# A change to a kernel

A Trainium2 kernel in raw Bass. Each change is traced through the code before it is run; then its result is given, and at the end why.

## The inputs

From the reference program:

~~~python
kernel_name = 'mk_sandwich_d1_jaxref_r8_8b87e7'
~~~

The reference program's inputs, by name, type and shape:

~~~text
L0_attn_hidden_states: float32 [2, 512, 512]
L0_attn_Wq_a: float32 [512, 192]
L0_attn_q_a_ln_w: float32 [192]
L0_attn_Wq_b: float32 [192, 6144]
L0_attn_Wkv_a: float32 [512, 128]
L0_attn_kv_a_ln_w: float32 [64]
L0_attn_Wkv_b: float32 [64, 8192]
L0_attn_Wo: float32 [4096, 512]
L0_ffn_w1q: float32 [1376, 128]
L0_ffn_a1: float32 [2, 512]
L0_ffn_b1: float32 [1376, 2]
L0_ffn_w3q: float32 [1376, 128]
L0_ffn_a3: float32 [2, 512]
L0_ffn_b3: float32 [1376, 2]
L0_ffn_w2q: float32 [512, 344]
L0_ffn_a2: float32 [2, 1376]
L0_ffn_b2: float32 [512, 2]
~~~

## The kernel

This version passes the check below. Parts that the changes do not touch are left out, as marked.

~~~python
import concourse.bass as bass
from concourse import mybir
import numpy as np
F32 = mybir.dt.float32
F32R = mybir.dt.float32r
ALU = mybir.AluOpType
ACT = mybir.ActivationFunctionType
AX = mybir.AxisListType
P = 128
BATCH, SEQ, D = 2, 512, 512
TOK = BATCH * SEQ
TB = TOK // P
QB = SEQ // P
DC = D // P
H, PAIRS = 32, 16
# ... lines 16 to 19 left out
SCALE = float(NOPE + ROPE) ** -0.5
# ... lines 21 to 25 left out
UNITS = 2 * QB
PU = BATCH * UNITS
HID, RANK = 1376, 2
# ... lines 29 to 33 left out
SV_COLS = 2 * RKV + 2 * D
# ... lines 35 to 38 left out
class Map:
    def __init__(self, nc, start, end):
        self.nc, self.at, self.end = nc, start, end
    def take(self, name, shape, dt=F32):
        t = self.nc.alloc_sbuf_tensor_at(name, shape, dt, offset=self.at)
        self.at += (4 * int(np.prod(shape[1:])) + 31) // 32 * 32
        assert self.at <= self.end, (name, self.at, self.end)
        return t
def build(nc, x_d, wa_d, lnw_d, cst_d, kcs_d, sq_d, sv_d, w13_d, bs_d, a13_d, a2_d, w2_d, b2_d, out_d):
    wvo_d = nc.dram_tensor("wvo_scratch", [PAIRS, P, D], F32, kind="Internal").ap()
    top = nc.sbuf_usable_end // 32 * 32
    start = (nc.sbuf_base + 63) // 64 * 64
    keep = Map(nc, start, top)
    ident = keep.take("ident", [P, P])
    keep_eps = keep.take("eps", [P, 8])
    cst = keep.take("cst", [P, 3 * SEQ + 8])
    ot = keep.take("ot", [P, TB, PAIRS, P])
    late = keep.at
# ... lines 57 to 61 left out
    att = Map(nc, late, top)
# ... lines 63 to 79 left out
    rb = att.take("rb", [P, QB, 2, RKV])
    rsb = att.take("rsb", [P, SEQ])
    vs = att.take("vs", [P, D])
    att.at += 32
    pt = att.take("pt", [P, 2, 2, QB, SEQ])
# ... lines 85 to 87 left out
    fir = Map(nc, start + 4 * P + 32 + CST_BYTES, late)
    xa = fir.take("xa", [P, TB, D])
    xn = fir.take("xn", [P, TB, D])
    xt_hi = fir.take("xt_hi", [P, 4, DC, P], F32R)
    xt_lo = fir.take("xt_lo", [P, 4, DC, P], F32R)
    qn = fir.take("qn", [P, TB, 2 * P])
    fi2 = Map(nc, att.at, top)
    wa = fi2.take("wa", [P, DC, LAT])
    wa_hi = fi2.take("wa_hi", [P, DC, LAT], F32R)
    wa_lo = fi2.take("wa_lo", [P, DC, LAT], F32R)
    lnw = fi2.take("lnw", [P, RQ + RKV])
    kcs = fi2.take("kcs", [P, QB, 2, ROPE])
    kra = fi2.take("kra", [P, TB, ROPE])
    krb = fi2.take("krb", [P, TB, ROPE])
    sqj = fi2.take("sqj", [P, 2, RQ])
    st1 = fi2.take("st1", [P, TB, 16])
    pro = Map(nc, late, top - 4 * 2 * PAIRS * D)
    wv_raw = pro.take("wv_raw", [P, 3, 2, D])
    o_s = pro.take("o_s", [P, 2, 2, PAIRS // 2, P], F32R)
# ... lines 107 to 119 stand in the diff
    w13_hi = ffn.take("w13_hi", [P, 2, HID], F32R)
    w13_lo = ffn.take("w13_lo", [P, 2, HID], F32R)
    bs_s = ffn.take("bs_s", [96, HID], F32R)
    xf_hi = ffn.take("xf_hi", [P, TOK], F32R)
    xf_lo = ffn.take("xf_lo", [P, TOK], F32R)
    b2 = ffn.take("b2", [P, D])
    a2 = ffn.take("a2", [P, RT, FOLD, 32])
    b2_s = ffn.take("b2_s", [P, D], F32R)
    l2 = ffn.take("l2", [P, 2, SEQ], F32R)
    sg = ffn.take("sg", [P, 2, SEQ])
    ff2 = Map(nc, top - 4 * 2 * PAIRS * D, top)
# ... lines 131 to 133 left out
    fs_lo = ff2.take("fs_lo", [P, 2, RT, SEQ], F32R)
    ff3 = Map(nc, late, late + 28 * 1024)
    wd = ff3.take("wd", [P, RT, D])
    wd_hi = ff3.take("wd_hi", [P, RT, D], F32R)
    wd_lo = ff3.take("wd_lo", [P, RT, D], F32R)
    z2 = ff3.take("z2", [P, 2, D])
# ... lines 140 to 147 stand in the diff
        return t % 2 if t else 6
    def sems(phase, words):
        return Semaphores((n, nc.alloc_semaphore(f"{phase}_{n}")) for n in words.split())
    f = sems("first", """eps_set table_set stats_made_raw ident_zero ident_made wa_in lnw_in cst_in kcs_in stats_made std_made rstd_made xn_made
        x_turned xt_hi_made xt_split wa_hi_made wa_split lat_made squares_summed std_rms_made rstd_rms_made
        qn_made krot_parts kvn_made qk_turned qk_hi_made qk_split""")
    x_in = [nc.alloc_semaphore(f"x_in{t}") for t in range(TB)]
    a = sems("attention", """sq_in sv_in wq_made wq_hi_made wq_split q_made q_rotated pe_added qt_hi_made qt_split
# ... lines 156 to 162 stand in the diff
        out_sent0 out_sent1""")
    xb = x_d.rearrange("b (t p) d -> (b t) p d", p=P)
    ob = out_d.rearrange("b (t p) d -> (b t) p d", p=P)
    block = nc.Block()
    with block:
        @block.sync
        def _(sp):
            sp.dma_start(xa[:, 0, :], xb[0]).then_inc(x_in[0], 16)
            sp.dma_start(wa[:, :, :], wa_d).then_inc(f.wa_in, 16)
            for t in range(1, 4):
                sp.dma_start(xa[:, t, :], xb[t]).then_inc(x_in[t], 16)
            sp.dma_start(lnw[:, :], lnw_d).then_inc(f.lnw_in, 16)
            sp.dma_start(kcs[:, :, :, :], kcs_d).then_inc(f.kcs_in, 16)
            sp.dma_start(sq[:, :], sq_d[0]).then_inc(a.sq_in, 16)
            for t in range(4, TB):
                sp.dma_start(xa[:, t, :], xb[t]).then_inc(x_in[t], 16)
            sp.dma_start(cst[:, :], cst_d).then_inc(f.cst_in, 16)
            sp.dma_start(sv[:, :], sv_d[0]).then_inc(a.sv_in, 16)
            with nc.sync.Fori(0, PAIRS - 1) as p:
                sp.wait_ge(a.wq_split, p + 1)
                sp.dma_start(sq[:, :], sq_d[bass.ds(p + 1, 1)].rearrange("a p n -> p (a n)")).then_inc(a.sq_in, 16)
                sp.wait_ge(a.wvo_made, p + 1)
                sp.dma_start(sv[:, :], sv_d[bass.ds(p + 1, 1)].rearrange("a p n -> p (a n)")).then_inc(a.sv_in, 16)
                sp.wait_ge(a.wvo_moved, p + 1)
                sp.dma_start(wvo_d[bass.ds(p, 1)].rearrange("a p n -> p (a n)"), vs[:, :]).then_inc(a.wvo_out, 16)
            sp.wait_ge(a.q_made, 4 * PAIRS)
            for k in range(PAIRS // 2):
                if k == 4:
                    sp.wait_ge(a.wvo_moved, PAIRS)
                    sp.dma_start(wvo_d[PAIRS - 1], vs[:, :]).then_inc(a.wvo_out, 16)
                if k >= 3:
                    sp.wait_ge(c.wv_split, 2 * (k - 2))
                if k == PAIRS // 2 - 1:
                    sp.wait_ge(a.wvo_out, 16 * PAIRS)
                sp.dma_start(wv_raw[:, k % 3, :, :], wvo_d[2 * k:2 * k + 2].rearrange("a p n -> p a n"))\
# ... lines 198 to 210 stand in the diff
            for sent in (g.out_sent0, g.out_sent1):
                sp.wait_ge(sent, 16 * (TB // 2))
        @block.gpsimd
        def _(pool):
            nc.gpsimd.memset(ident[:, :], 0.0).then_inc(f.ident_zero, 1)
            pool.wait_ge(f.ident_zero, 1)
            nc.gpsimd.affine_select(out=ident[:, :], in_=ident[:, :], compare_op=ALU.not_equal, fill=1.0,
                                    base=0, pattern=[[-1, P]], channel_multiplier=1).then_inc(f.ident_made, 1)
            for k in range(DC):
                pool.wait_ge(f.wa_hi_made, k + 1)
                nc.gpsimd.tensor_tensor(wa_lo[:, k, :], wa[:, k, :], wa_hi[:, k, :].bitcast(F32), ALU.subtract)\
                  .then_inc(f.wa_split, 1)
            def add_rotated(gi, h, spread_before=None):
# ... lines 224 to 226 left out
                nc.gpsimd.tensor_tensor(qrot[RKV:P, h, :], qrot[RKV:P, h, :], qswp[RKV:P, h, :], ALU.add)\
                  .then_inc(a.pe_added, 1)
            def spread(m, added, first=False):
# ... lines 230 to 234 left out
                nc.gpsimd.tensor_copy(rb[:, :, :, :],
                                      rinv.rearrange("p (h i) -> p i h", h=2).unsqueeze(3).to_broadcast([P, QB, 2, RKV]))\
# ... lines 237 to 243 left out
                        add_rotated(4 * p + 4 + h, h, 2 * p + 1 if h == 0 else None)
                spread(2 * p + 1, 4 * p + (4 if last else 6))
            for h in range(2):
                add_rotated(h, h)
            body(0, first=True)
# ... lines 249 to 254 stand in the diff
                    for k in range(1, FOLD):
                        pool.wait_ge(g.gu_made, 12 * hf + 4 * r + k + 1)
                        if (hf, r, k) != (0, 0, 1):
                            pool.wait_ge(g.fold_added, 3 * (3 * hf + r) + k - 1)
                        at = lambda q: (12 * hf + 4 * r + q) % 8
                        nc.gpsimd.tensor_tensor(fs[0:n, hf, r, :], gu[0:n, at(0), :] if k == 1 else fs[0:n, hf, r, :],
                                                gu[0:n, at(k), :], ALU.add).then_inc(g.fold_added, 1)
        @block.scalar
        def _(act):
            def lat_view(t):
                return bank[2 + t % 2]
            def weights_hi(w, first=False):
# ... lines 267 to 271 left out
                nc.scalar.activation(w1_hi[:, :, 0:RKV], pv[:, 0], ACT.Copy)
                nc.scalar.activation(w1_hi[:, :, RKV:P], rv[:, 0], ACT.Copy)
                nc.scalar.activation(w2[:, :, 0:RKV], pv[:, 1], ACT.Copy)
                nc.scalar.activation(w2[:, :, RKV:P], rv[:, 1], ACT.Copy).then_inc(a.wq_hi_made, 1)
            def query_hi(gi, b, h, s_done=None):
# ... lines 277 to 279 left out
                nc.scalar.activation(qt_hi[:, b, h, :], qrot[:, h, :], ACT.Copy).then_inc(a.qt_hi_made, 1)
            def exponent(U, k, s_first=False, old=None):
                n = P * (k % QB + 1)
# ... lines 283 to 287 left out
                nc.scalar.activation(pr[:, k % 4, 0:n], ss[:, k % 2, 0:n], ACT.Exp, bias=negmax[:, k % 8:k % 8 + 1],
                                     scale=-1.0, accum_out=rsum[:, k:k + 1]).then_inc(a.exp_made, 1)
            def move_p(U, k, old=None):
                i, h, b = k % QB, k // QB % 2, k // UNITS
# ... lines 292 to 294 left out
                nc.scalar.activation(pt[:, b, h, 0:i + 1, i * P:(i + 1) * P],
                                     bank[2 + k % 2][:, 0:(i + 1) * P].rearrange("p (j q) -> p j q", q=P),
                                     ACT.Copy).then_inc(a.p_moved, 1)
            def move_r(m, first=False):
# ... lines 299 to 301 left out
                nc.scalar.activation(rsb[:, :], bank[XB][:, :], ACT.Copy).then_inc(a.r_moved, 1)
            def split_weights(q):
                act.wait_ge((c.wv_in0, c.wv_in1, c.wv_in2)[q // 2 % 3], 16 * (q // 6 + 1))
                nc.scalar.activation(wv[:, slot(q), 0, :], wv_raw[:, q // 2 % 3, q % 2, :], ACT.Copy)\
                  .then_inc(c.wv_hi_made, 1)
            def split_output(t, hh):
                if t:
                    act.wait_ge(c.o_used, 2 * t + hh - 1)
                if hh:
                    act.wait_ge(a.o_scaled, 2 * PAIRS - (1 if t < QB else 0))
# ... lines 312 to 318 stand in the diff
                                     scale=cst[0:96, 3 * SEQ + 1:3 * SEQ + 2]).then_inc(c.lp_hi_made, 1)
            def second_deviation(u):
                act.wait_ge(c.dve_step, 7 * u + 7)
# ... lines 322 to 330 stand in the diff
                    if last and k == 6:
                        split_output(0, 0)
                    if last and k in (13, 14):
                        if k == 13:
                            act.wait_ge(a.o_made, 2 * PAIRS - 1)
# ... lines 336 to 344 left out
                    if k in (2, 4):
                        h = (k - 2) // 2
                        query_hi(4 * p + 2 + h, 1, h, None if first else PU * (p - 1) + UNITS + QB * (h + 1))
                    if k in (10, 12) and not last:
                        h = (k - 10) // 2
                        query_hi(4 * p + 4 + h, 0, h, PU * p + QB * (h + 1))
# ... lines 351 to 354 left out
                    if k == 9:
# ... lines 356 to 358 left out
                        nc.scalar.activation(vs[:, :], bank[XB][:, :], ACT.Copy).then_inc(a.wvo_moved, 1)
# ... lines 360 to 365 left out
            for t in range(TB + 4):
                if 0 <= t - 3 < TB:
                    u = t - 3
                    act.wait_ge(f.lat_made, u + 1)
                    nc.scalar.activation(sqj[:, 0, :], lat_view(u)[:, 0:RQ], ACT.Square, scale=RQ ** -0.5,
                                         accum_out=st1[:, u, 10:11]).then_inc(f.squares_summed, 1)
                    nc.scalar.activation(sqj[:, 1, 0:RKV], lat_view(u)[:, RQ:RQ + RKV], ACT.Square, scale=RKV ** -0.5,
                                         accum_out=st1[:, u, 11:12]).then_inc(f.squares_summed, 1)
# ... lines 374 to 376 left out
                if 0 <= t - 1 < TB:
# ... lines 378 to 381 left out
                    nc.scalar.activation(xt_hi[:, u % 4, :, :], bank[u % 2][:, :].rearrange("p (c n) -> p c n", c=DC),
                                         ACT.Copy).then_inc(f.xt_hi_made, 1)
                if 0 <= t - 4 < TB:
# ... lines 385 to 387 left out
                    nc.scalar.activation(ql_hi[:, :, u * P:(u + 1) * P],
                                         tq[:, 0:2 * P].rearrange("p (c n) -> p c n", c=2), ACT.Copy)
                    nc.scalar.activation(kt_hi[:, u * P:(u + 1) * P], tq[:, 2 * P:3 * P], ACT.Copy)\
                      .then_inc(f.qk_hi_made, 1)
                if t == 0:
                    act.wait_ge(f.wa_in, 16)
                    for k in range(DC):
                        nc.scalar.activation(wa_hi[:, k, :], wa[:, k, :], ACT.Copy).then_inc(f.wa_hi_made, 1)
# ... lines 396 to 411 left out
            split_output(0, 1)
            move_r(2 * PAIRS - 1)
            for q in range(10, PAIRS):
                if q == 10:
                    act.wait_ge(a.o_made, 2 * PAIRS)
                if q == 14:
                    act.wait_ge(a.o_scaled, 2 * PAIRS)
                split_weights(q)
# ... lines 420 to 451 stand in the diff
            def down_hi(hf, r):
                n = RROWS[r]
                act.wait_ge(g.fold_added, 3 * (3 * hf + r + 1))
                nc.scalar.activation(fs_hi[0:n, hf, r, :], fs[0:n, hf, r, :], ACT.Copy).then_inc(g.fs_hi_made, 1)
            def lora_down_hi(hf):
                act.wait_ge(g.la_made, RT * (hf + 1))
                nc.scalar.activation(l2[:, hf, :], bank[3][:, :], ACT.Copy, scale=LORA_SCALE).then_inc(g.l2_hi_made, 1)
            for hf in range(2):
                for n in range(12):
                    G, rows = 12 * hf + n, RROWS[n // FOLD]
                    act.wait_ge(g.gate_made, G + 1)
                    if G >= 2:
                        act.wait_ge(g.gu_made, G - 1)
                    nc.scalar.activation(sg[0:rows, G % 2, :], bank[5 + G % 2][0:rows, :], ACT.Silu)\
# ... lines 466 to 471 stand in the diff
                    if G == 5:
                        lora_hi(TB - 1)
                        nc.scalar.activation(xf_hi[:, SEQ:TOK], xft[:, SEQ:TOK], ACT.Copy).then_inc(g.xf_hi_made, 1)
                    if G == 5:
                        act.wait_ge(g.wd_in, 16)
                        nc.scalar.activation(wd_hi[:, :, :], wd[:, :, :], ACT.Copy).then_inc(g.wd_hi_made, 1)
                    if n in (7, 11):
                        down_hi(hf, n // FOLD - 1)
                    if G == 13:
                        down_hi(0, RT - 1)
                    if G == 14:
                        lora_down_hi(0)
                    if G == 7:
                        act.wait_ge(g.b2_in, 16)
                        nc.scalar.activation(b2_s[:, :], b2[:, :], ACT.Copy).then_inc(g.b2_hi_made, 1)
            down_hi(1, RT - 1)
            lora_down_hi(1)
            for t in range(TB):
# ... lines 490 to 493 left out
                nc.scalar.activation(z2[:, t % 2, :], bank[YB[t % 3]][:, :], ACT.Identity, scale=st3[:, t % 2, 9:10],
                                     bias=st3[:, t % 2, 10:11]).then_inc(g.z_made, 1)
        @block.vector
        def _(dve):
            def weights_lo(w):
# ... lines 499 to 501 left out
                for cols, src in ((slice(0, RKV), pv), (slice(RKV, P), rv)):
                    nc.vector.tensor_tensor(w1_lo[:, :, cols], src[:, 0], w1_hi[:, :, cols].bitcast(F32), ALU.subtract)
                    last = nc.vector.tensor_tensor(w2[64:P, :, cols], src[64:P, 1], w2[64:P, :, cols].bitcast(F32),
                                                   ALU.subtract)
                last.then_inc(a.wq_split, 1)
            def rotate_swapped(gi, h, first=False):
# ... lines 508 to 511 left out
                nc.vector.tensor_tensor(qswp[64:96, h, :], G[96:128, :], sin1[96:128, :], ALU.mult)
                nc.vector.tensor_tensor(qswp[96:128, h, :], G[64:96, :], sin1[64:96, :], ALU.mult)
            def rotate_own(gi, h, first=False):
                if not first:
                    dve.wait_ge(a.qt_split, gi - 1)
                nc.vector.tensor_tensor(qrot[:, h, :], bank[6 + h][:, :], cos1, ALU.mult).then_inc(a.q_rotated, 1)
            def query_lo(gi, b, h):
                dve.wait_ge(a.qt_hi_made, gi + 1)
                nc.vector.tensor_tensor(qt_lo[:, b, h, :], qrot[:, h, :], qt_hi[:, b, h, :].bitcast(F32), ALU.subtract)\
                  .then_inc(a.qt_split, 1)
            def mask_and_max(U, k, first=False):
                n = P * (k % QB + 1)
# ... lines 524 to 527 left out
                nc.vector.tensor_tensor_reduce(out=ss[:, k % 2, 0:n], in0=bank[k % 2][:, 0:n], in1=mask[:, SEQ - n:SEQ],
                                               scale=-SCALE, scalar=3.4e38, op0=ALU.add, op1=ALU.min,
                                               accum_out=negmax[:, k % 8:k % 8 + 1]).then_inc(a.s_masked, 1)
# ... lines 531 to 535 left out
            def scale_o(m, p, b):
                dve.wait_ge(a.r_moved, m + 1)
                dve.wait_ge(a.o_made, m + 1)
                nc.vector.tensor_tensor(ot[:, b * QB:(b + 1) * QB, bass.ds(p, 1), :].rearrange("p t a n -> p t (a n)"),
                                        bank[4][:, :].rearrange("p (t n) -> p t n", t=QB),
                                        rsb[:, :].rearrange("p (t n) -> p t n", t=QB), ALU.mult).then_inc(a.o_scaled, 1)
            def split_weights(q):
# ... lines 543 to 549 left out
                nc.vector.tensor_tensor(wv[:, slot(q), 1, :], raw, wv[:, slot(q), 0, :].bitcast(F32), ALU.subtract)\
                  .then_inc(c.wv_split, 1)
            def split_output(t, hh):
                dve.wait_ge(c.o_hi_made, 2 * t + hh + 1)
                nc.vector.tensor_tensor(o_s[:, hh, 1, :, :], ot[:, t, 8 * hh:8 * hh + 8, :],
                                        o_s[:, hh, 0, :, :].bitcast(F32), ALU.subtract).then_inc(c.o_split, 1)
            def lora_lo(u):
                dve.wait_ge(c.lp_hi_made, u + 1)
                for k, l in enumerate((lg, lu)):
                    last = nc.vector.scalar_tensor_tensor(l[64:96, u * P:(u + 1) * P], bank[4][64:96, 0:P],
                                                          cst[64:96, 3 * SEQ + k:3 * SEQ + k + 1],
                                                          l[64:96, u * P:(u + 1) * P].bitcast(F32),
                                                          ALU.mult, ALU.subtract)
                last.then_inc(c.lp_split, 1)
            def body(p, first=False, last=False):
                for k in range(PU):
# ... lines 566 to 568 left out
                    if last and k == 7:
                        split_output(0, 0)
# ... lines 571 to 605 left out
            def normalise(t):
# ... lines 607 to 609 left out
                nc.vector.tensor_scalar(xn[:, t, :], xa[:, t, :], st1[:, t, 6:7], st1[:, t, 9:10],
                                        ALU.subtract, ALU.mult).then_inc(f.xn_made, 1)
            moments(0)
            for t in range(TB + 4):
                if 0 <= t - 2 < TB:
                    u = t - 2
                    dve.wait_ge(f.xt_hi_made, u + 1)
                    nc.vector.tensor_tensor(xt_lo[:, u % 4, :, :], bank[u % 2][:, :].rearrange("p (c n) -> p c n", c=DC),
                                            xt_hi[:, u % 4, :, :].bitcast(F32), ALU.subtract).then_inc(f.xt_split, 1)
                if 0 <= t - 3 < TB:
                    u = t - 3
                    lat, q = bank[2 + u % 2], u % QB
# ... lines 622 to 626 left out
                    nc.vector.tensor_tensor(kra[:, u, :], lat[:, RQ + RKV:LAT], kcs[:, q, 0, :], ALU.mult)\
                      .then_inc(f.krot_parts, 1)
                    nc.vector.tensor_tensor(krb[:, u, 0:HR], lat[:, LAT - HR:LAT], kcs[:, q, 1, 0:HR], ALU.mult)\
                      .then_inc(f.krot_parts, 1)
                    nc.vector.tensor_tensor(krb[:, u, HR:ROPE], lat[:, RQ + RKV:LAT - HR], kcs[:, q, 1, HR:ROPE],
                                            ALU.mult).then_inc(f.krot_parts, 1)
                    dve.wait_ge(f.rstd_rms_made, u + 1)
                    rq, rc = st1[:, u, 14:15], st1[:, u, 15:16]
                    nc.vector.scalar_tensor_tensor(qn[:, u, 0:RQ], lat[:, 0:RQ], rq, lnw[:, 0:RQ], ALU.mult, ALU.mult)
                    nc.vector.scalar_tensor_tensor(qn[:, u, RQ:2 * P], lat[:, P:RQ], rq, lnw[:, P:RQ], ALU.mult, ALU.mult)\
                      .then_inc(f.qn_made, 1)
                    nc.vector.scalar_tensor_tensor(kvn[:, u, 0:RKV], lat[:, RQ:RQ + RKV], rc, lnw[:, RQ:RQ + RKV],
                                                   ALU.mult, ALU.mult)
                    dve.wait_ge(f.krot_parts, 3 * (u + 1))
                    nc.vector.tensor_tensor(kvn[:, u, RKV:P], kra[:, u, :], krb[:, u, :], ALU.add).then_inc(f.kvn_made, 1)
# ... lines 642 to 647 left out
                if 0 <= t - 4 < TB:
# ... lines 649 to 651 left out
                    nc.vector.tensor_tensor(ql_lo[:, :, u * P:(u + 1) * P],
                                            tq[:, 0:2 * P].rearrange("p (c n) -> p c n", c=2),
                                            ql_hi[:, :, u * P:(u + 1) * P].bitcast(F32), ALU.subtract)
                    nc.vector.tensor_tensor(kt_lo[:, u * P:(u + 1) * P], tq[:, 2 * P:3 * P],
                                            kt_hi[:, u * P:(u + 1) * P].bitcast(F32), ALU.subtract)\
# ... lines 657 to 673 left out
            split_output(0, 1)
# ... lines 675 to 683 left out
            def normalise_sum(u):
                dve.wait_ge(c.std2_made, u + 1)
                nc.vector.reciprocal(st2[:, 11:12], st2[:, 8:9]).then_inc(c.rstd2_made, 1)
                dve.wait_ge(c.rstd2_made, u + 1)
                nc.vector.tensor_scalar(xn2[:, :], x1[:, u, :], st2[:, 6:7], st2[:, 11:12],
                                        ALU.subtract, ALU.mult).then_inc(c.xn2_made, 1)
                dve.wait_ge(c.xn2_made, u + 1)
                if u:
# ... lines 692 to 707 stand in the diff
                    step(nc.vector.reciprocal(st2[:, 9:10], st2[:, 8:9]), c.dve_step)
                    step(nc.vector.tensor_scalar(st2[:, 10:11], st2[:, 6:7], st2[:, 9:10], -1.0, ALU.mult, ALU.mult),
                         c.dve_step)
                    dve.wait_ge(c.z_made, u + 1)
                    if u == 0:
                        dve.wait_ge(c.x1_in, 16)
                    step(nc.vector.tensor_tensor(x1[:, u, :], x1[:, u, :], xn2[:, :], ALU.add), c.dve_step)
# ... lines 715 to 722 stand in the diff
                                            ALU.subtract).then_inc(g.w_split, 1)
                if t == 6:
                    dve.wait_ge(g.bs_hi_made, 1)
                    nc.vector.tensor_tensor(bs_s[32:64, :], bs[32:64, :], bs_s[32:64, :].bitcast(F32), ALU.subtract)\
                      .then_inc(g.bs_split, 1)
                    dve.wait_ge(g.xf_hi_made, 1)
                    nc.vector.tensor_tensor(xf_lo[:, 0:SEQ], xft[:, 0:SEQ], xf_hi[:, 0:SEQ].bitcast(F32), ALU.subtract)\
                      .then_inc(g.xf_split, 1)
            def down_lo(hf, r):
                n = RROWS[r]
                dve.wait_ge(g.fs_hi_made, 3 * hf + r + 1)
                nc.vector.tensor_tensor(fs_lo[0:n, hf, r, :], fs[0:n, hf, r, :], fs_hi[0:n, hf, r, :].bitcast(F32),
                                        ALU.subtract).then_inc(g.fs_split, 1)
            def lora_down_lo(hf):
                dve.wait_ge(g.l2_hi_made, hf + 1)
                nc.vector.scalar_tensor_tensor(l2[:, hf, :], bank[3][:, :], cst[:, 3 * SEQ + 2:3 * SEQ + 3],
                                               l2[:, hf, :].bitcast(F32), ALU.mult, ALU.subtract).then_inc(g.l2_split, 1)
            for hf in range(2):
                for n in range(12):
# ... lines 742 to 747 left out
                    nc.vector.tensor_tensor(gu[0:rows, G % 8, :], bank[(7, 2)[G % 2]][0:rows, :], sg[0:rows, G % 2, :],
                                            ALU.mult).then_inc(g.gu_made, 1)
                    if G == 1:
                        normalise_sum(TB - 1)
                        lora_lo(TB - 2)
                    if G == 5:
                        lora_lo(TB - 1)
                        dve.wait_ge(g.xf_hi_made, 2)
                        nc.vector.tensor_tensor(xf_lo[:, SEQ:TOK], xft[:, SEQ:TOK], xf_hi[:, SEQ:TOK].bitcast(F32),
                                                ALU.subtract).then_inc(g.xf_split, 1)
                    if G == 6:
                        dve.wait_ge(g.wd_hi_made, 1)
                        nc.vector.tensor_tensor(wd_lo[:, :, :], wd[:, :, :], wd_hi[:, :, :].bitcast(F32), ALU.subtract)\
                          .then_inc(g.wd_split, 1)
                    if G == 8:
                        dve.wait_ge(g.b2_hi_made, 1)
                        nc.vector.scalar_tensor_tensor(b2[:, :], b2[:, :], cst[:, 3 * SEQ + 3:3 * SEQ + 4],
                                                       b2_s[:, :].bitcast(F32), ALU.mult, ALU.subtract)\
                          .then_inc(g.b2_lo_made, 1)
                        dve.wait_ge(g.b2_lo_made, 1)
                        nc.vector.tensor_scalar(b2_s[:, :], b2[:, :], cst[:, 3 * SEQ + 4:3 * SEQ + 5], None, ALU.mult)\
# ... lines 769 to 780 left out
            for t in range(TB + 1):
# ... lines 782 to 787 left out
                if t:
                    u = t - 1
                    dve.wait_ge(g.z_made, u + 1)
                    if u >= 2:
                        dve.wait_ge((g.out_sent0, g.out_sent1)[u % 2], 16 * (u // 2))
                    nc.vector.tensor_tensor(yo[:, u % 2, :], x1[:, u, :], z2[:, u % 2, :], ALU.add).then_inc(g.out_made, 1)
                if t < TB:
# ... lines 795 to 797 left out
                    nc.vector.tensor_scalar(st[:, 10:11], st[:, 6:7], st[:, 9:10], -1.0, ALU.mult, ALU.mult)\
                      .then_inc(g.shift_made, 1)
        @block.tensor
        def _(pe):
# ... lines 802 to 813 left out
            def query(gi, b, h, w=None, first=False):
# ... lines 815 to 818 left out
                out, tok = bank[6 + h][:, :], slice(b * SEQ, (b + 1) * SEQ)
# ... lines 820 to 822 left out
            def scores(U, k, gi, first=False):
                i, h, b = k % QB, k // QB % 2, k // UNITS
# ... lines 825 to 828 left out
                keys = slice(b * SEQ, b * SEQ + (i + 1) * P)
                three(bank[k % 2][:, 0:(i + 1) * P], qt_hi[:, b, h, i * P:(i + 1) * P], qt_lo[:, b, h, i * P:(i + 1) * P],
                      kt_hi[:, keys], kt_lo[:, keys], True, True).then_inc(a.s_made, 1)
            def turn_p(U, k, first=False):
# ... lines 833 to 835 left out
                for j in range(k % QB + 1):
                    last = nc.tensor.transpose(bank[2 + k % 2][:, j * P:(j + 1) * P], pr[:, k % 4, j * P:(j + 1) * P],
                                               ident[:, :])
                last.then_inc(a.p_turned, 1)
            def output(m, b, js, first=False):
# ... lines 841 to 844 left out
                for j in js:
                    for h in range(2):
                        last = nc.tensor.matmul(bank[4][RKV * h:RKV * (h + 1), j * P:SEQ], kvn[:, QB * b + j, 0:RKV],
                                                pt[:, b, h, j, j * P:SEQ], start=(j == 0), stop=(j == QB - 1),
                                                skip_group_check=True)
                if QB - 1 in js:
                    last.then_inc(a.o_made, 1)
            def turn_r(m):
                pe.wait_ge(a.rb_made, m + 1)
                for i in range(QB):
                    last = nc.tensor.transpose(bank[XB][:, i * P:(i + 1) * P], rb[:, i, :, :].rearrange("p h n -> p (h n)"),
                                               ident[:, :])
                last.then_inc(a.r_made, 1)
            def absorb_output(p):
                pe.wait_ge(a.sv_in, 16 * (p + 1))
                for h in range(2):
                    last = nc.tensor.matmul(bank[XB][RKV * h:RKV * (h + 1), :], sv[:, h * RKV:(h + 1) * RKV],
# ... lines 862 to 868 stand in the diff
                    q = 8 * hh + k
                    if t == 0:
                        pe.wait_ge(c.wv_split, q + 1)
                    last = three(bank[product(t)][:, :], o_s[:, hh, 0, k, :], o_s[:, hh, 1, k, :],
                                 wv[:, slot(q), 0, :], wv[:, slot(q), 1, :], q == 0, q == PAIRS - 1)
                if PAIRS // 2 - 1 in ks:
                    last.then_inc(c.o_used, 1)
            def body(p, first=False, last=False):
                for k in range(PU):
                    n = k + 2
                    if n < PU:
                        scores(PU * p + n, n, 4 * p + n // QB)
# ... lines 881 to 925 left out
            for t in range(TB + 4):
                if 0 <= t - 1 < TB:
# ... lines 928 to 931 left out
                    for k in range(DC):
                        last = nc.tensor.transpose(bank[u % 2][:, k * P:(k + 1) * P], xn[:, u, k * P:(k + 1) * P],
                                                   ident[:, :])
                    last.then_inc(f.x_turned, 1)
                if 0 <= t - 4 < TB:
# ... lines 937 to 944 left out
                    nc.tensor.transpose(tq[:, 0:P], qn[:, u, 0:P], ident[:, :])
                    nc.tensor.transpose(tq[:, P:2 * P], qn[:, u, P:2 * P], ident[:, :])
                    nc.tensor.transpose(tq[:, 2 * P:3 * P], kvn[:, u, :], ident[:, :]).then_inc(f.qk_turned, 1)
                if t == 2:
                    absorb_query(0)
                if t == TB:
                    pe.wait_ge(f.qk_split, QB)
                    for h in range(2):
                        query(h, 0, h, 0 if h == 0 else None, first=True)
                if 0 <= t - 2 < TB:
# ... lines 955 to 958 left out
                    for k in range(DC):
                        if u == 0:
                            pe.wait_ge(f.wa_split, k + 1)
                        last = three(bank[2 + u % 2][:, 0:LAT], xt_hi[:, u % 4, k, :], xt_lo[:, u % 4, k, :],
                                     wa_hi[:, k, :], wa_lo[:, k, :], k == 0, k == DC - 1)
                    last.then_inc(f.lat_made, 1)
                if t in (TB + 2, TB + 3):
                    scores(t - TB - 2, t - TB - 2, 0, first=True)
            body(0, first=True)
            with nc.tensor.Fori(1, PAIRS - 1) as p:
                body(p)
            body(PAIRS - 1, last=True)
# ... lines 971 to 990 stand in the diff
            project(0, 0, (6, 7))
# ... lines 992 to 1001 stand in the diff
                out = bank[5 + G % 2 if which == 0 else (7, 2)[G % 2]][0:rows, :]
                three(out, w13_hi[:, which, j:j + rows], w13_lo[:, which, j:j + rows], xf_hi[:, tok], xf_lo[:, tok],
                      True, False)
                return nc.tensor.matmul(out, bs_s[:, j:j + rows], (lg, lu)[which][0:96, tok], start=False, stop=True)
            def lora_down(hf, r):
# ... lines 1007 to 1018 left out
            pe.wait_ge(c.lp_split, QB)
            for hf in range(2):
                for n in range(12):
# ... lines 1022 to 1024 left out
                    if G == 12:
                        pe.wait_ge(g.xf_split, 2)
                        pe.wait_ge(c.lp_split, TB)
                    if G >= 2:
                        pe.wait_ge(g.silu_made, G - 1)
                    gate_or_up(0, G, n, hf).then_inc(g.gate_made, 1)
                    if G >= 2:
# ... lines 1032 to 1042 stand in the diff
                        lora_down(0, RT - 1)
            pe.wait_ge(g.wd_split, 1)
            pe.wait_ge(g.b2_split, 1)
            for t in range(TB):
                if t == 1:
                    lora_down(1, RT - 1)
                hf, q = t // QB, t % QB * P
                pe.wait_ge(g.fs_split, 3 * (hf + 1))
                pe.wait_ge(g.l2_split, hf + 1)
                if t >= 3:
                    pe.wait_ge(g.z_made, t - 2)
# ... lines 1054 to 1059 left out
def kernel(**inputs):
    import concourse.bacc as bacc
    from concourse.bass_utils import run_bass_kernel_spmd
    I = {k.removeprefix("L0_"): np.asarray(v) for k, v in inputs.items()}
    x = I["attn_hidden_states"]
    f32 = np.float32
    evens_odds = np.r_[0:ROPE:2, 1:ROPE:2]
    def put(shape, *parts):
        a = np.zeros(shape, f32)
        for at, v in parts:
            a[at] = v
        return a
    wkv_a = np.concatenate([I["attn_Wkv_a"][:, :RKV], I["attn_Wkv_a"][:, RKV:][:, evens_odds]], 1)
    wa = np.concatenate([I["attn_Wq_a"], wkv_a], 1).reshape(DC, P, LAT).transpose(1, 0, 2)
    lnw = np.broadcast_to(np.concatenate([I["attn_q_a_ln_w"], I["attn_kv_a_ln_w"]]), (P, RQ + RKV))
    inv = (1.0 / f32(10000.0) ** (np.arange(0, ROPE, 2, dtype=f32) / f32(ROPE))).astype(f32)
    ang = np.outer(np.arange(SEQ, dtype=f32), inv).astype(f32)
    cos, sin = np.cos(ang).astype(f32), np.sin(ang).astype(f32)
    cst = np.zeros((P, 3 * SEQ + 8), f32)
    cst[:, SEQ - P:SEQ] = np.where(np.arange(P)[None, :] > np.arange(P)[:, None], f32(-BIG), f32(0))
    cst[:64, SEQ:2 * SEQ] = 1
    cst[64:, SEQ:2 * SEQ] = np.concatenate([cos.T, cos.T])
# ... lines 1082 to 1086 left out
    for k in range(FOLD):
        cst[32 * k + RANK:32 * k + 2 * RANK, 3 * SEQ + 2] = LORA_SCALE
        cst[32 * k + 2 * RANK:32 * k + 3 * RANK, 3 * SEQ + 3] = 1
        cst[32 * k:32 * k + 3 * RANK, 3 * SEQ + 4] = [1] * RANK + [-1] * 2 * RANK
    kcs = np.concatenate([cos, cos, -sin, sin], 1).reshape(QB, P, 2, ROPE).transpose(1, 0, 2, 3)
    wq = I["attn_Wq_b"].reshape(RQ, H, NOPE + ROPE)
    wkv = I["attn_Wkv_b"].reshape(RKV, H, NOPE + VD)
    qT = wq[:, :, :NOPE].transpose(1, 2, 0)
    qT = np.concatenate([qT, qT[:, :, P:]], 2).reshape(PAIRS, 2, NOPE, 2 * P).transpose(0, 2, 1, 3)
    kT = wkv[:, :, :NOPE].transpose(1, 2, 0).reshape(PAIRS, 2, NOPE, RKV).transpose(0, 2, 1, 3)
    pe = wq[:, :, NOPE:][:, :, evens_odds].reshape(RQ, PAIRS, 2, ROPE).transpose(1, 0, 2, 3)
    sq = np.concatenate([qT.reshape(PAIRS, P, -1), kT.reshape(PAIRS, P, -1), pe[:, :P].reshape(PAIRS, P, -1),
                         np.concatenate([pe[:, P:], pe[:, P:]], 1).reshape(PAIRS, P, -1)], 2)
    vT = wkv[:, :, NOPE:].transpose(1, 2, 0).reshape(PAIRS, 2, VD, RKV).transpose(0, 2, 1, 3)
    wo = I["attn_Wo"].reshape(PAIRS, 2, VD, D).transpose(0, 2, 1, 3)
    sv = np.concatenate([vT.reshape(PAIRS, P, -1), wo.reshape(PAIRS, P, -1)], 2)
# ... lines 1103 to 1111 stand in the diff
                                  for g in range(3)])
    w2 = put((P, RT, D), *[((slice(0, RROWS[r]), r), I["ffn_w2q"].T[r * P:r * P + RROWS[r]]) for r in range(RT)])
    b2 = put((P, D), *[(slice(32 * k + g * RANK, 32 * k + (g + 1) * RANK), I["ffn_b2"].T)
                       for k in range(FOLD) for g in range(3)])
    nc = bacc.Bacc("TRN2", target_bir_lowering=False, num_devices=1)
    arrays = dict(x=x, wa=wa, lnw=lnw, cst=cst, kcs=kcs, sq=sq, sv=sv, w13=w13, bs=bs, a13=a13, a2=a2, w2=w2, b2=b2)
    arrays = {k: np.ascontiguousarray(v) for k, v in arrays.items()}
# ... lines 1119 to 1123 left out
~~~

## The check

Each version is built for the chip and then run in the instruction-level simulator with its race detector on. The run must end, and the outputs must be finite and agree with the reference within bounds. A version can fail by a data race, a semaphore race, a deadlock, NaN or inf, wrong values, a read of memory that it has not written, or a refusal by the build. The simulator fills memory that was never written with NaN and refuses most reads of bytes that still belong to an earlier tile.

## Change 1, to the kernel above

~~~diff
--- before.py
+++ after.py
@@ -107,13 +107,15 @@
     x1 = pro.take("x1", [P, TB, D])
     xn2 = pro.take("xn2", [P, D])
     fold = pro.take("fold", [P, P])
-    xn2t = pro.take("xn2t", [P, DC, P])
+    lt = pro.take("lt", [P, 96])
     xft = pro.take("xft", [P, TOK])
-    a13 = pro.take("a13", [P, DC, 96])
     lg = pro.take("lg", [P, TOK], F32R)
     lu = pro.take("lu", [P, TOK], F32R)
     w13 = pro.take("w13", [P, 2, HID])
     st2 = pro.take("st2", [P, 16])
+    pr2 = Map(nc, late, late + 4 * 6 * D)
+    a13 = pr2.take("a13", [P, 2 * RANK, D])
+    dot = pr2.take("dot", [P, 2, D])
     wv = Map(nc, top - 4 * 2 * PAIRS * D, top).take("wv", [P, PAIRS, 2, D], F32R)
     bs = nc.alloc_sbuf_tensor_at("bs", [96, HID], F32, offset=start + 4 * P + 32)
     ffn = Map(nc, start + 4 * P + 32 + CST_BYTES, late)
@@ -140,8 +142,6 @@
     yo = ff3.take("yo", [P, 2, D])
     st3 = ff3.take("st3", [P, 2, 16])
     bank = [nc.alloc_psum_tensor(f"bank{i}", [P, 512], F32) for i in range(8)]
-    def turned(u):
-        return 2 if u < TB - 1 else 0
     def slot(q):
         return (15, 14, 13, 12, 11, 10, 5, 4, 3, 2, 9, 8, 7, 6, 1, 0)[q]
     def product(t):
@@ -156,7 +156,7 @@
         s_made s_masked exp_made p_turned p_moved o_made rinv_made rb_made r_made r_moved o_scaled
         wvo_made wvo_moved wvo_out""")
     c = sems("projection", """rstd2_made xn2_made wv_in0 wv_in1 wv_in2 wv_copied wv_hi_made wv_split o_hi_made o_split o_used x1_in w13_in bs_in a13_in
-        dve_step act_step std1_made z_made std2_made fold_made y_turned xt2_moved xf_moved lp_made lp_hi_made lp_split""")
+        dve_step act_step std1_made z_made std2_made fold_made dots_raw dots_made o_lo_made lt_zero y_turned xt2_moved lp_hi_made lp_split""")
     g = sems("forward", """wd_in b2_in a2_in w_hi_made w_split xf_hi_made xf_split bs_hi_made bs_split bs_fixed wd_hi_made wd_split
         gate_made up_made silu_made gu_made la_made fold_added fs_hi_made fs_split l2_hi_made l2_split
         b2_hi_made b2_lo_made b2_split y_made moments_raw moments_made std_made rstd_made shift_made z_made out_made
@@ -198,13 +198,15 @@
                   .then_inc((c.wv_in0, c.wv_in1, c.wv_in2)[k % 3], 16)
             sp.wait_ge(a.o_scaled, 2 * PAIRS)
             sp.dma_start(x1[:, :, :], xb.rearrange("t p d -> p t d")).then_inc(c.x1_in, 16)
+            sp.wait_ge(c.wv_split, PAIRS)
+            sp.dma_start(a13[:, :, :], a13_d).then_inc(c.a13_in, 16)
             sp.dma_start(w13[:, :, :], w13_d).then_inc(c.w13_in, 16)
-            sp.dma_start(a13[:, :, :], a13_d).then_inc(c.a13_in, 16)
             sp.dma_start(bs[:, :], bs_d).then_inc(c.bs_in, 16)
             sp.wait_ge(c.o_used, 2 * TB)
             sp.dma_start(a2[:, :, :, :], a2_d).then_inc(g.a2_in, 16)
+            sp.dma_start(b2[:, :], b2_d).then_inc(g.b2_in, 16)
+            sp.wait_ge(c.dots_made, TB)
             sp.dma_start(wd[:, :, :], w2_d).then_inc(g.wd_in, 16)
-            sp.dma_start(b2[:, :], b2_d).then_inc(g.b2_in, 16)
             for t in range(TB):
                 sp.wait_ge(g.out_made, t + 1)
                 sp.dma_start(ob[t], yo[:, t % 2, :]).then_inc((g.out_sent0, g.out_sent1)[t % 2], 16)
@@ -249,6 +251,11 @@
             with nc.gpsimd.Fori(1, PAIRS - 1) as p:
                 body(p)
             body(PAIRS - 1, last=True)
+            for t in range(1, TB):
+                for hh in range(2):
+                    pool.wait_ge(c.o_hi_made, 2 * t + hh + 1)
+                    nc.gpsimd.tensor_tensor(o_s[:, hh, 1, :, :], ot[:, t, 8 * hh:8 * hh + 8, :],
+                                            o_s[:, hh, 0, :, :].bitcast(F32), ALU.subtract).then_inc(c.o_lo_made, 1)
             for hf in range(2):
                 for r in range(RT):
                     n = RROWS[r]
@@ -312,7 +319,7 @@
                 nc.scalar.activation(o_s[:, hh, 0, :, :], ot[:, t, 8 * hh:8 * hh + 8, :], ACT.Copy)\
                   .then_inc(c.o_hi_made, 1)
             def lora_hi(u):
-                act.wait_ge(c.lp_made, u + 1)
+                act.wait_ge(c.y_turned, u + 1)
                 nc.scalar.activation(lg[0:96, u * P:(u + 1) * P], bank[4][0:96, 0:P], ACT.Copy,
                                      scale=cst[0:96, 3 * SEQ:3 * SEQ + 1])
                 nc.scalar.activation(lu[0:96, u * P:(u + 1) * P], bank[4][0:96, 0:P], ACT.Copy,
@@ -322,9 +329,6 @@
                 nc.scalar.activation(st2[:, 8:9], st2[:, 7:8], ACT.Sqrt, bias=eps_ln).then_inc(c.std2_made, 1)
             def move_turned(u):
                 act.wait_ge(c.y_turned, u + 1)
-                if u:
-                    act.wait_ge(c.lp_made, u)
-                nc.scalar.activation(xn2t[:, :, :], bank[turned(u)][:, :].rearrange("p (c n) -> p c n", c=DC), ACT.Copy)
                 nc.scalar.activation(xft[:, u * P:(u + 1) * P], bank[3][:, 0:P], ACT.Copy).then_inc(c.xt2_moved, 1)
             def body(p, first=False, last=False):
                 for k in range(PU):
@@ -420,32 +424,30 @@
             for t in range(TB + 1):
                 if 0 < t < TB:
                     split_output(t, 1)
-                if 0 <= t - 3 < TB - 2:
-                    lora_hi(t - 3)
-                if 0 <= t - 2 < TB - 1:
-                    u = t - 2
-                    move_turned(u)
                 if 0 <= t - 1 < TB:
                     u = t - 1
                     act.wait_ge(c.dve_step, 7 * u + 2)
                     nc.scalar.activation(st2[:, 8:9], st2[:, 7:8], ACT.Sqrt, bias=eps_ln).then_inc(c.std1_made, 1)
                     act.wait_ge(c.dve_step, 7 * u + 4)
                     if u:
-                        act.wait_ge(c.y_turned, u)
+                        act.wait_ge(c.dots_made, u)
                     nc.scalar.activation(xn2[:, :], bank[product(u)][:, :], ACT.Identity, scale=st2[:, 9:10],
                                          bias=st2[:, 10:11]).then_inc(c.z_made, 1)
                     if t < TB:
                         second_deviation(u)
                 if t + 1 < TB:
                     split_output(t + 1, 0)
+                if 2 <= t < TB:
+                    move_turned(t - 2)
+                    lora_hi(t - 2)
                 if t == 4:
                     act.wait_ge(c.o_used, 6)
-                    act.wait_ge(c.o_split, 6)
+                    act.wait_ge(c.o_lo_made, 4)
                     act.wait_ge(c.w13_in, 16)
                 if t in (4, 5):
                     nc.scalar.activation(w13_hi[:, t - 4, :], w13[:, t - 4, :], ACT.Copy).then_inc(g.w_hi_made, 1)
                 if t == 6:
-                    act.wait_ge(c.o_split, 10)
+                    act.wait_ge(c.o_lo_made, 8)
                     act.wait_ge(c.bs_in, 16)
                     nc.scalar.activation(bs_s[:, :], bs[:, :], ACT.Copy).then_inc(g.bs_hi_made, 1)
                     nc.scalar.activation(xf_hi[:, 0:SEQ], xft[:, 0:SEQ], ACT.Copy).then_inc(g.xf_hi_made, 1)
@@ -466,6 +468,7 @@
                       .then_inc(g.silu_made, 1)
                     if G == 1:
                         second_deviation(TB - 1)
+                        move_turned(TB - 2)
                         lora_hi(TB - 2)
                     if G == 4:
                         move_turned(TB - 1)
@@ -692,16 +695,26 @@
                     dve.wait_ge(c.y_turned, u)
                 nc.vector.tensor_reduce(fold[:, :], xn2[:, :].rearrange("p (c n) -> p n c", c=DC), AX.X, ALU.add)\
                   .then_inc(c.fold_made, 1)
+                if u == 0:
+                    dve.wait_ge(c.a13_in, 16)
+                    dve.wait_ge(c.lt_zero, 1)
+                for j in range(2 * RANK):
+                    if u or j >= 2:
+                        dve.wait_ge(c.dots_raw, 2 * RANK * u + j - 1)
+                    nc.vector.tensor_tensor_reduce(out=dot[:, j % 2, :], in0=xn2[:, :], in1=a13[:, j, :], scale=1.0, scalar=0.0,
+                                                   op0=ALU.mult, op1=ALU.add, accum_out=lt[:, j:j + 1])\
+                      .then_inc(c.dots_raw, 1)
+                dve.wait_ge(c.dots_raw, 2 * RANK * (u + 1))
+                nc.vector.tensor_copy(lt[:, 32:96].rearrange("p (g n) -> p g n", n=32)[:, :, 0:2 * RANK],
+                                      lt[:, 0:2 * RANK].unsqueeze(1).to_broadcast([P, 2, 2 * RANK]))\
+                  .then_inc(c.dots_made, 1)
             for q in range(10, PAIRS):
                 split_weights(q)
+            nc.vector.memset(lt[:, :], 0.0).then_inc(c.lt_zero, 1)
             for t in range(TB + 1):
                 if 0 <= t - 1 < TB:
                     dve.wait_ge(c.o_used, 2 * t)
                     statistics(st2, bank[product(t - 1)][:, :], c.dve_step)
-                if 0 < t < TB:
-                    split_output(t, 1)
-                if 0 <= t - 3 < TB - 2:
-                    lora_lo(t - 3)
                 if 0 <= t - 1 < TB:
                     u = t - 1
                     dve.wait_ge(c.std1_made, u + 1)
@@ -715,8 +728,8 @@
                     statistics(st2, x1[:, u, :], c.dve_step)
                     if t < TB:
                         normalise_sum(u)
-                if t + 1 < TB:
-                    split_output(t + 1, 0)
+                if 2 <= t < TB:
+                    lora_lo(t - 2)
                 if t in (4, 5):
                     dve.wait_ge(g.w_hi_made, t - 3)
                     nc.vector.tensor_tensor(w13_lo[:, t - 4, :], w13[:, t - 4, :], w13_hi[:, t - 4, :].bitcast(F32),
@@ -862,7 +875,10 @@
                                             sv[:, 2 * RKV + h * D:2 * RKV + (h + 1) * D], start=True, stop=True)
                 last.then_inc(a.wvo_made, 1)
             def project(t, hh, ks=range(PAIRS // 2)):
-                pe.wait_ge(c.o_split, 2 * t + hh + 1)
+                if t:
+                    pe.wait_ge(c.o_lo_made, 2 * t + hh - 1)
+                else:
+                    pe.wait_ge(c.o_split, hh + 1)
                 if t >= 2 and hh == 0:
                     pe.wait_ge(c.z_made, t - 1)
                 for k in ks:
@@ -971,20 +987,12 @@
             output(2 * PAIRS - 1, 1, [0, 1, 2, 3])
             def turn_y(u):
                 pe.wait_ge(c.fold_made, u + 1)
+                pe.wait_ge(c.dots_made, u + 1)
                 if u:
                     pe.wait_ge(c.xt2_moved, u)
-                for k in range(DC):
-                    nc.tensor.transpose(bank[turned(u)][:, k * P:(k + 1) * P], xn2[:, k * P:(k + 1) * P], ident[:, :])
-                nc.tensor.transpose(bank[3][:, 0:P], fold[:, :], ident[:, :]).then_inc(c.y_turned, 1)
-            def lora_latents(u):
-                pe.wait_ge(c.xt2_moved, u + 1)
-                if u:
                     pe.wait_ge(c.lp_split, u)
-                else:
-                    pe.wait_ge(c.a13_in, 16)
-                for k in range(DC):
-                    last = nc.tensor.matmul(bank[4][0:96, 0:P], a13[:, k, :], xn2t[:, k, :], start=(k == 0), stop=(k == DC - 1))
-                last.then_inc(c.lp_made, 1)
+                nc.tensor.transpose(bank[3][:, 0:P], fold[:, :], ident[:, :])
+                nc.tensor.transpose(bank[4][0:96, 0:P], lt[:, :], ident[:, :]).then_inc(c.y_turned, 1)
             pe.wait_ge(a.r_moved, 2 * PAIRS - 1)
             turn_r(2 * PAIRS - 1)
             pe.wait_ge(a.s_masked, PU * PAIRS)
@@ -992,10 +1000,9 @@
             project(0, 1)
             for t in range(1, TB):
                 project(t, 0)
+                if t >= 2:
+                    turn_y(t - 2)
                 project(t, 1)
-                turn_y(t - 1)
-                if t >= 2:
-                    lora_latents(t - 2)
             def gate_or_up(which, G, n, hf):
                 r, k = n // FOLD, n % FOLD
                 rows, j, tok = RROWS[r], k * W2C + r * P, slice(hf * SEQ, (hf + 1) * SEQ)
@@ -1032,11 +1039,11 @@
                         pe.wait_ge(g.gu_made, G - 1)
                     gate_or_up(1, G, n, hf).then_inc(g.up_made, 1)
                     if G == 0:
-                        lora_latents(TB - 2)
+                        turn_y(TB - 2)
                     if G == 4:
                         turn_y(TB - 1)
                     if G == 5:
-                        lora_latents(TB - 1)
+                        pe.wait_ge(c.xt2_moved, TB)
                     if n in (5, 9):
                         lora_down(hf, n // FOLD - 1)
                     if G == 13:
@@ -1103,9 +1110,7 @@
     w13 = np.stack([I["ffn_w1q"].T, I["ffn_w3q"].T], 1)
     bs = put((96, HID), *[(slice(32 * g + 2 * k, 32 * g + 2 * k + 2), I[n].T)
                           for g in range(3) for k, n in enumerate(("ffn_b1", "ffn_b3"))])
-    a13 = put((P, DC, 96), *[((slice(None), slice(None), slice(32 * g + 2 * k, 32 * g + 2 * k + 2)),
-                              I[n].reshape(RANK, DC, P).transpose(2, 1, 0))
-                             for g in range(3) for k, n in enumerate(("ffn_a1", "ffn_a3"))])
+    a13 = np.broadcast_to(np.concatenate([I["ffn_a1"], I["ffn_a3"]]), (P, 2 * RANK, D))
     a2r = I["ffn_a2"].reshape(RANK, FOLD, W2C)
     a2 = put((P, RT, FOLD, 32), *[((slice(0, RROWS[r]), r, slice(None), slice(g * RANK, (g + 1) * RANK)),
                                    a2r[:, :, r * P:r * P + RROWS[r]].transpose(2, 1, 0)) for r in range(RT)
~~~

### Trace

1. Hunks in order.
- Map: `xn2t` (2048 B) and the old `a13` (1536 B) leave `pro`, and `lt` [P,96] enters. New map `pr2` at `late` holds `a13` [P,4,512] and `dot` [P,2,512].
- `turned` is removed. Semaphores `dots_raw dots_made o_lo_made lt_zero` are added, and `xf_moved lp_made` removed.
- Sync: the `a13` DMA goes behind `wv_split`, `wd` behind `dots_made`, and `b2` earlier.
- Pool: takes the low halves of `o_s` for t=1..7.
- Scalar: `lora_hi`, `move_turned`, waits for `xn2` and `ot`, and placement.
- Vector: `normalise_sum` gains four dot products and a copy, `lt` gets a memset, and `split_output(t>0)` goes.
- Tensor: `project` waits on `o_lo_made`; `turn_y` transposes `fold` into bank 3 and `lt` into bank 4; `lora_latents` is removed.
- Host: `a13` becomes a broadcast of a1 and a3 rows.

2. Space. `pr2` is given 4*6*512 = 12288 B. `a13` takes 4*512*4 = 8192 and `dot` takes 2*512*4 = 4096, sum 12288, so `assert self.at <= self.end` holds exactly. `wv_raw` is the first take of `pro`, 3*2*512*4 = 12288 B, so `pr2` lies over it alone. `pro` shrinks by 3200 B.

3. Is `wv_raw` dead when `a13` lands? Sync does `sp.wait_ge(c.wv_split, PAIRS)` first. The subtract that raises `wv_split` comes after the high copy of the same q, so both readers are done, and so are the DMAs that filled it. `dot` is first written by DVE after `dve.wait_ge(c.a13_in, 16)`. Both bytes ranges are handed over in order.

4. `ff3` also starts at `late`: `wd` at 0..6144 and `wd_hi` at 6144..12288 cover `a13` and `dot`. The `wd` DMA waits `dots_made` 8, raised after `dots_raw` 32; `wd_hi` is written after `wd_in`. `wd_lo`, `z2` and `yo` lie over `o_s`, dead at `o_used` 16. `b2` lives in `ffn` over old `ot` bytes, and its DMA also sits behind `o_used` 16. No overlap in time.

5. `lt` at late+47616 is memset right after `split_weights(15)`. Could attention data still be in use there? ACT waits `a.o_scaled, 2 * PAIRS` before q=14, and DVE's split of q=14 needs ACT's high copy. `o_scaled` 32 follows `o_made` and `r_moved`, which follow the last matmuls and transposes. The `vs` stores are covered too, since the k=7 load waits `wvo_out` 16*16. That suspicion ends there. The lines naming the attention buffers are left out, but all their users are finished.

6. Dots, u=0: `xn2_made` 1 is awaited, then `a13_in` and `lt_zero`. j=0 and j=1 use dot[0] and dot[1]; j=2 waits `dots_raw` 1, j=3 waits 2. The copy waits 4. u=1: j=0 waits 3, so the j=2 writer of dot[0] is complete; j=1 waits 4. u=7, j=3: wait 30. Every reuse of a `dot` slot has its predecessor complete. The scalar read-after-write of `lt[:, 0:4]` has its wait, which the Trainium skill's VectorE page demands even on one engine.

7. Who reads `lt`? Apart from DVE's own copy, only `turn_y(u)`, after `dots_made` u+1. Its overwrite at u comes after `dve.wait_ge(c.y_turned, u)` at the head of the fold. Columns 4..31, 36..63 and 68..95 keep the memset zero, so no NaN enters the transpose. Operand [128,96] gives output [96,128] in bank 4, one bank, with fp32 on both sides: legal.

8. Values. Accumulation is sum(xn2*a13[j]) from 0.0; the existing mask call uses the same `scale`, `scalar`, `op0`, `op1` roles. Old columns 32g+2k+r held a1 for k=0 and a3 for k=1. New columns 0,1 are a1, 2,3 are a3, copied to 32 and 64. Row-major D order of `xn2` matches. Same numbers reach bank 4 rows 0..95.

9. `xn2` reuse. PE no longer reads it. ACT's z(u) waits `dots_made` u, which follows fold and all four dots of u-1. That closes the overwrite.

10. Banks. turn_y(u) waits `xt2_moved` u for bank 3 and `lp_split` u for bank 4. ACT reads bank 4 first; DVE reads it only after `lp_hi_made`; so no two engines share the bank. For u=0, bank 4's last reader was `scale_o`, earlier on DVE than `fold_made`; bank 3's P moves precede the last `output`. At G=5 `lora_down(0,0)` writes bank 3: the inserted `pe.wait_ge(c.xt2_moved, TB)` takes over the wait lost with `lora_latents`. Banks 0 and 2 lose users only.

11. Pool's low halves. (t,hh)=(1,0): Pool waits `o_hi_made` 3; ACT made it after `o_used` 1, so PE has finished reading the old o_s[0]. PE waits `2*t+hh-1` = 1 for it, and for (7,1) it waits 14, the total of Pool's increments. ACT's next write to o_s[hh,0] waits `o_used`, which implies Pool's read is over. `project(0,·)` keeps `o_split` 1 and 2, both still produced. SBUF operands only, as GpSimd needs.

12. `ot` overwritten by `ffn`. w13_hi and w13_lo end at 22016 B, inside t=0..2 (24576). ACT waits `o_lo_made` 4, which is t=1,2; t=0 follows from `o_used` 6. At t=6, `o_lo_made` 8 covers t=1..4 (to 40960), and `xf_lo` ends at 35712. Matches the former 6 and 10.

13. Deadlock, t=1: DVE normalise_sum(0) needs a13, whose DMA needs DVE's earlier splits: fine. t=2: PE project(2,0), then turn_y(0) on `dots_made` 1 from DVE's t=1. ACT t=2 does z(1) on `dots_made` 1, split(3,0) on `o_used` 5, move_turned(0), lora_hi(0). DVE t=2: normalise_sum(1) waits `y_turned` 1, then lora_lo(0). t=7: turn_y(5) needs `xt2_moved` 5 and `lp_split` 5, from t=6. No cycle.

14. Tail. After G=0, turn_y(6) needs fold 7, `xt2_moved` 6, `lp_split` 6: all from t=7. ACT G=1: deviation(7), move(6), lora_hi(6). DVE G=1: normalise_sum(7) waits `y_turned` 7, then lora_lo(6). turn_y(7) after G=4 needs `lp_split` 7, done at DVE G=1, and PE's G=4 already needed DVE's G=2 or later. ACT G=4 moves it; PE G=5 waits 8. ACT G=5 waits `wd_in`, released by `dots_made` 8 at DVE G=1. It drains.

15. `xft` half 0 at ACT t=6 needs moves 0..3; moves 0..4 are done. Hidden lines could name `lp_made` or `turned`; the printed users are all replaced.

16. Weighing: no fault was met. The riskiest new access is the `a13`/`dot` overlay on `wv_raw`, closed by `sp.wait_ge(c.wv_split, PAIRS)` and `dve.wait_ge(c.a13_in, 16)`. The forecast is that the version passes, with small doubt left for omitted lines.

Verdict before the run: it passes the check (chance of passing: 88 in 100).

### Result

The version failed with a data race.

~~~text
RaceCondition: Single-core race (core 0)
READ(xft_94) without proper synchronization with prior op WRITE(xft_94) which is Activation instruction #830, but this READ is only synchronized with Activation instructions through #828.
Prior Instruction I-1067 : ACT Activation wait:S[projection_y_turned]>=8 out=[dt.float32@xft_94_set+896:[[1024, 128], [1, 128]]] in=[dt.float32@bank3_set:[[512, 128], [1, 128]], 0, 1, 0] func=ActivationFunctionType.Copy  update:S[projection_xt2_moved]++1
Current Instruction I-1074 : ACT Activation out=[dt.float32r@xf_hi_106_set+512:[[1024, 128], [1, 512]]] in=[dt.float32@xft_94_set+512:[[1024, 128], [1, 512]], 0, 1, 0] func=ActivationFunctionType.Copy  update:S[forward_xf_hi_made]++1
~~~

## Trying a fix

The message names two ACT instructions: prior I-1067 (#830) is `move_turned(TB - 1)`, writing `xft` at +896 after `y_turned` 8; current I-1074 reads `xft[:, SEQ:TOK]` into `xf_hi`, synchronized only through #828. The move runs at G=4, the read at G=5 behind `lora_hi(TB - 1)`. That helper formerly waited `lp_made` 8, which PE raised after `xt2_moved` 8. The change made it wait `y_turned` 8, which precedes the move; `turn_y(7)` waits only `xt2_moved` 7. The inserted `pe.wait_ge(c.xt2_moved, TB)` orders PE, not ACT. A repair can make ACT wait for its own move, directly before the read, leaving `lora_hi` free. The first half at t=6 is sound: `y_turned` 5 follows `xt2_moved` 4, covering moves 0..3.

~~~diff
--- before.py
+++ after.py
@@ -475,4 +475,5 @@
                     if G == 5:
                         lora_hi(TB - 1)
+                        act.wait_ge(c.xt2_moved, TB)
                         nc.scalar.activation(xf_hi[:, SEQ:TOK], xft[:, SEQ:TOK], ACT.Copy).then_inc(g.xf_hi_made, 1)
                     if G == 5:
~~~

`xt2_moved` receives one increment per move, so 8 means that all eight blocks of `xft` have landed, including +896. ACT issued the eighth move at G=4, before the new wait, so no cycle can form. DVE's `xf_lo` read follows `xf_hi_made` 2 and inherits the order. No space or count changes. The remaining risk is a second fault that this stop hid, in the later tail or in omitted lines. Chance of passing: 90 in 100.

The patched version passed the check.

The run confirms that the one wait removes the reported race and that no later stop shows; the patched version was not run on a chip. It cures the fault: ACT's read of the second half now follows the completion of its own last write to `xft`. All of the change is kept. What it gives up is that ACT may no longer start this copy before that move completes. The printed code shows no second place to mend.

## Why change 1 failed

The deciding rule is the one the check applies in its message: program order on ACT does not count as completion. The Trainium skill's VectorE page likewise says that a same-engine read-after-write needs a semaphore. Before the change a round trip through PE, which waited on `xt2_moved` before raising `lp_made`, carried ACT's own completion back to it. Chip harm is not settled: three activations stand between the pair, and that page measured one intervening operation as sufficient on DVE only.

The trace in hindsight. Step 15 went wrong: "`xft` half 0 at ACT t=6 needs moves 0..3; moves 0..4 are done." It took issue on ACT for completion. Half 0 is in fact ordered, through `turn_y(4)`, but the step did not show that. It never tested the second half, where move 7 is the last and no later `turn_y` follows to carry its completion.

Step 10 saw that `pe.wait_ge(c.xt2_moved, TB)` replaced a wait lost with `lora_latents`, yet checked it only for PE and bank 3. Step 14 listed ACT's move at G=4 and its work at G=5 without the read of `xft`. Following the removed `lp_made` wait in `lora_hi` back to its source would have shown which order vanished. Step 16's "no fault was met" falls with this. The byte totals in steps 2 and 12 stand.

To carry over. When a wait is moved to an earlier semaphore or a round trip through another engine is removed, list every completion the old wait implied, the waiting engine's own earlier writes included. Then check each later read or overwrite that relied on one of them, above all in the last trip, where no next iteration supplies the order.
